# A change to a kernel

A Trainium2 kernel in raw Bass for eight cores. Each change is traced through the code before it is run; then its result is given, and at the end why.

## The inputs

From the reference program:

~~~python
kernel_name = 'mk_seq_preln_d1_jaxref_1024_d74f6b'
def setup_inputs(seed: int = 0):
    np.random.seed(seed)
    _w = jnp.asarray
    def _L0_attn_setup():
        import math
        import jax, jax.numpy as jnp
        import numpy as np
        HEADS = 16
        REL_WINDOW = 128
        key = jax.random.key(seed)
        k1, k2, k3, k4, k5 = jax.random.split(key, 5)
        b, s, d = (2, 2048, 1024)
        hd = d // HEADS
        R = 2 * REL_WINDOW + 1
        return {'x': jax.random.normal(k1, (b, s, d), dtype=jnp.float32), 'Wqkv': jax.random.normal(k2, (3 * d, d), dtype=jnp.float32) * (1.0 / math.sqrt(d)), 'bqkv': jax.random.normal(k3, (3 * d,), dtype=jnp.float32) * 0.02, 'Wr': jax.random.normal(k4, (R, hd), dtype=jnp.float32) * (1.0 / math.sqrt(hd)), 'br': jax.random.normal(k5, (R,), dtype=jnp.float32) * 0.02}
    _L0_attn_in = _L0_attn_setup()
    def _L0_ffn_setup():
        import jax, jax.numpy as jnp
        import numpy as np
        H_DIM, E_DIM = (1024, 512)
        N_SHARED, N_ROUTED, TOP_K = (2, 16, 4)
        B, S = (4, 2048)
        key = jax.random.key(seed)
        ks = jax.random.split(key, 6)
        sc = 1.0 / np.sqrt(H_DIM)
        ec = 1.0 / np.sqrt(E_DIM)
        return {'x': jax.random.normal(ks[0], (B, S, H_DIM), dtype=jnp.float32), 'shared_up': jax.random.uniform(ks[1], (N_SHARED, E_DIM, H_DIM), jnp.float32, -sc, sc), 'shared_down': jax.random.uniform(ks[2], (N_SHARED, H_DIM, E_DIM), jnp.float32, -ec, ec), 'routed_up': jax.random.uniform(ks[3], (N_ROUTED, E_DIM, H_DIM), jnp.float32, -sc, sc), 'routed_down': jax.random.uniform(ks[4], (N_ROUTED, H_DIM, E_DIM), jnp.float32, -ec, ec), 'router_w': jax.random.uniform(ks[5], (N_ROUTED, H_DIM), jnp.float32, -sc, sc)}
    _L0_ffn_in = _L0_ffn_setup()
    _d = {
        "L0_attn_x": _L0_attn_in["x"],
        "L0_attn_Wqkv": _L0_attn_in["Wqkv"],
        "L0_attn_bqkv": _L0_attn_in["bqkv"],
        "L0_attn_Wr": _L0_attn_in["Wr"],
        "L0_attn_br": _L0_attn_in["br"],
        "L0_ffn_shared_up": _L0_ffn_in["shared_up"],
        "L0_ffn_shared_down": _L0_ffn_in["shared_down"],
        "L0_ffn_routed_up": _L0_ffn_in["routed_up"],
        "L0_ffn_routed_down": _L0_ffn_in["routed_down"],
        "L0_ffn_router_w": _L0_ffn_in["router_w"],
    }
    _x0 = _d["L0_attn_x"]
    _d["L0_attn_x"] = jax.random.normal(jax.random.fold_in(jax.random.key(seed), 1), (4, 4096, 1024), dtype=_x0.dtype)
    del _x0
    return _d
~~~

## The kernel

This version passes the check below. Parts that the changes do not touch are left out, as marked.

~~~python
import contextlib
import numpy as np
import ml_dtypes
import concourse.bass as bass
import concourse.mybir as mybir
from concourse.bass_utils import run_bass_kernel_spmd
F32 = mybir.dt.float32
BF16 = mybir.dt.bfloat16
AF = mybir.ActivationFunctionType
ALU = mybir.AluOpType
AX = mybir.AxisListType
BF = ml_dtypes.bfloat16
H, HD, D, S, NQ = 16, 64, 1024, 4096, 2048
NKC, NQT, NE, ED = 32, 16, 18, 512
NG = 32
EPS = 1e-5
MSLACK = 24.0
VR, VL, VO, VB = 0, 1, 2, 3
def band_piece(kc, qt):
    p = (kc if kc != 31 else -1) - qt + 1
    return p if 0 <= p < 3 else None
BAND = (20, 22, 24, 26, 28, 30)
def kc_at(c):
    q4, i = 4 * (c // NKC % 4), c % NKC
    if i in BAND:
        return (q4 - 1 + BAND.index(i)) % NKC
    return (q4 + 5 + i - sum(b < i for b in BAND)) % NKC
def rp_step(g, j):
    return (2 if g == 0 else 22 if g == 1 else (g - 1) * NKC + 13) + 2 * j
def score_banks():
    qk, rp, had, k = {}, {}, [None] * 3, 0
    for c in range(NG * NKC):
        n = 3 if c < (NG - 1) * NKC else 2
        k = k % n
        qk[c] = (k, had[k])
        had[k] = ("exp", c)
        k += 1
        for g in (0, c // NKC + 1):
            for j in range(4):
                if g < NG and rp_step(g, j) == c:
                    k = k % n
                    rp[g, j] = (k, had[k])
                    had[k] = ("rp", g, j)
                    k += 1
    return qk, rp, had[2]
def up_at(th, e, i):
    if e < 2:
        return th * 144 + i // 4 * 8 + e * 4 + i % 4
    return th * 144 + e * 8 + i
def down_at(th, e, i):
    if e < 2:
        return th * 288 + i // 8 * 16 + e * 8 + i % 8
    return th * 288 + e * 16 + i
def q_spans(qblk, kc):
    out = []
    for j in range(4):
        qt = qblk * 4 + j
        if band_piece(kc, qt) is not None:
            v = VB
        elif kc >= 16:
            v = VO
        else:
            v = VR if kc > qt else VL
        if out and out[-1][2] == v:
            out[-1][1] = j + 1
        else:
            out.append([j, j + 1, v])
    return out
def build_program():
    nc = bass.Bass("TRN2", target_bir_lowering=False)
    es = contextlib.ExitStack()
    din = lambda n, s, dt=F32: nc.dram_tensor(n, s, dt, kind="ExternalInput")
# ... lines 73 to 84 left out
    out_d = nc.dram_tensor("out", [D, NQ], F32, kind="ExternalOutput")
    k_hbm = nc.dram_tensor("k_hbm", [8, 128, S], BF16)
    q_hbm = nc.dram_tensor("q_hbm", [8, 128, NQ], BF16)
    v_hbm = nc.dram_tensor("v_hbm", [NKC, 128, D], BF16)
    e_hbm = nc.dram_tensor("e_hbm", [2, 64, NQ], BF16)
    gate_hbm = nc.dram_tensor("gate_hbm", [2, 16, 1024], BF16)
    rp_hbm = nc.dram_tensor("rp_hbm", [2, 8, 128, 512], BF16)
    sbt = lambda n, s, dt: es.enter_context(nc.sbuf_tensor(n, s, dt))
    x_own = sbt("x_own", [128, 16384], F32)
    big1 = sbt("big1", [128, 24576], BF16)
    f32s = sbt("f32s", [128, 8192], F32)
# ... lines 96 to 113 left out
    wrt_sb = sbt("wrt_sb", [128, 128], BF16)
    rowbf = sbt("rowbf", [128, 2048], BF16)
    X_B = bass.AP(x_own, 0, [[16384, 128], [1, 16384]]).bitcast(BF16)
    B1_F = bass.AP(big1, 0, [[24576, 128], [1, 24576]]).bitcast(F32)
    F32S_B = bass.AP(f32s, 0, [[8192, 128], [1, 8192]]).bitcast(BF16)
    wq, wk, wv = [X_B[:, i * 8192:(i + 1) * 8192] for i in range(3)]
    xslab = [x_own[:, 12288:16384], B1_F[:, 4096:8192]]
    xlnsl = [big3[:, 0:4096], big3[:, 4096:8192], big1[:, 0:4096]]
    T1 = f32c[:, 0:1024]
# ... lines 123 to 128 left out
    vstage = [F32S_B[:, 6144 + i * 1024:7168 + i * 1024] for i in range(2)]
    xsq = [F32S_B[:, 8192 + i * 512:8704 + i * 512] for i in range(2)]
    ebf = F32S_B[0:64, 8192:12288]
    kaug = [[big1[:, (b * 2 + hh) * 4096:(b * 2 + hh + 1) * 4096] for hh in range(2)]
            for b in range(2)]
    qaug = [[big1[:, 16384 + (b * 2 + hh) * 2048:16384 + (b * 2 + hh + 1) * 2048]
             for hh in range(2)] for b in range(2)]
    vaug = [F32S_B[:, b * 6144:(b + 1) * 6144] for b in range(2)]
    rpsb = F32S_B[:, 12288:16384]
    pos = [big3[:, b * 3072:(b + 1) * 3072] for b in range(2)]
    pch = [bfc[:, i * 1024:(i + 1) * 1024] for i in range(4)]
    osb = [edgt[:, 0:512], edgt[:, 512:1024]]
    rec = edgt[:, 1024:1536]
    onm = edgt[:, 1536:2048]
    ptmp = f32c[:, 0:128]
    xln2 = [big1[:, 0:8192], big1[:, 8192:16384]]
    act = [big3[:, 0:4096], big3[:, 4096:8192]]
    wup = [F32S_B[:, 0:4096], F32S_B[:, 12288:16384]]
    wdn = [big1[:, 16384:20480], F32S_B[:, 6144:10240]]
    gateT = [big1[0:16, 20480:21504], big1[0:16, 21504:22528]]
    gbc = [bfc[:, 0:1024], bfc[:, 1024:2048]]
    route = bass.AP(bfc, 0, [[4096, 128], [1, 4096]]).bitcast(F32)[:, 1024:2048]
    W0, W1, W2, KEEP = [route[:, i * 128:(i + 1) * 128].rearrange("p (t e) -> p t e", t=8)
                        for i in range(4)]
    MX, SM = route[:, 512:520], route[:, 520:528]
# ... lines 154 to 156 left out
    BC2e = [f32c[:, 1536:2048] if blk == 1 else f32c[:, 3584:4096] for blk in range(4)]
    xsqe = [rowbf[:, i * 512:(i + 1) * 512] for i in range(4)]
    SP = [es.enter_context(nc.psum_tensor("SP0", [128, 1024], F32)),
          es.enter_context(nc.psum_tensor("SP1", [128, 1024], F32))]
    OA = es.enter_context(nc.psum_tensor("OA", [128, 512], F32))
    OB = es.enter_context(nc.psum_tensor("OB", [128, 512], F32))
    SP.append(es.enter_context(nc.psum_tensor("SP2", [128, 1024], F32)))
    PP = [SP[2][:, 0:512], SP[2][:, 512:1024]]
    qk_bank, rp_bank, st_had = score_banks()
    OO = [OA, OB]
    VP = SP[0]
    UP = [SP[0][:, 0:512], SP[0][:, 512:1024]]
    DN = [SP[1][:, 0:512], SP[1][:, 512:1024], OA[:, :], OB[:, :]]
    NRM = SP[1][0:64, 0:512]
    EDP = SP[1][0:64, 512:1024]
    def sems(names):
        return [es.enter_context(nc.semaphore(n)) for n in names.split()]
    d_const, d_w, d_wk, d_wq, d_wv, d_br, d_xo, d_e = sems(
        "d_const d_w d_wk d_wq d_wv d_br d_xo d_e")
    d_x = sems("d_x0 d_x1")
    d_vst = sems("d_vst0 d_vst1")
# ... lines 178 to 185 left out
    d_v = sems("d_v0 d_v1")
    d_va = sems("d_va0 d_va1 d_va2")
    d_q = sems("d_q0 d_q1")
    d_er = sems("d_er0 d_er1")
    d_pos = sems("d_pos0 d_pos1")
    d_rpw, t_rp, v_rp, v_patch = sems("d_rpw t_rp v_rp v_patch")
    t_qk, s_exp, t_pv, t_oa, v_oa, v_ob, v_epf = sems("t_qk s_exp t_pv t_oa v_oa v_ob v_epf")
    d_wrt, d_gst, d_out = sems("d_wrt d_gst d_out")
    d_gb = sems("d_gb0 d_gb1")
    d_wu = sems("d_wu0 d_wu1")
    d_wd = sems("d_wd0 d_wd1")
    v_c2, v_q2, s_c2, s_q2, t_s2, v_st2, v_var2, s_rs2, v_x2 = sems(
        "v_c2 v_q2 s_c2 s_q2 t_s2 v_st2 v_var2 s_rs2 v_x2")
    t_lg, v_lg, s_ex, v_g, t_gt, v_gt = sems("t_lg v_lg s_ex v_g t_gt v_gt")
    t_u, s_u, v_ac, t_d, v_d = sems("t_u s_u v_ac t_d v_d")
    pr_base = [16 * s if s < 4 else 64 + 8 * (s - 4) for s in range(9)]
    def sync_x(E, s_i):
        E.dma_start(out=xslab[s_i % 2].rearrange("p (c q) -> p c q", c=8),
                    in_=bass.AP(xT, s_i * 512, [[S, 128], [128 * S, 8], [1, 512]])
                    ).then_inc(d_x[s_i % 2], 16)
    def sync_q_rows(E, g):
        b, ch, q0 = g % 2, g // 4, (g % 4) * 512
        for hh in range(2):
            E.dma_start(out=qaug[b][hh][0:64, :].rearrange("p (v q) -> p v q", v=4),
                        in_=bass.AP(q_hbm, (ch * 128 + hh * 64) * NQ + q0,
                                    [[NQ, 64], [0, 4], [1, 512]])).then_inc(d_q[b], 16)
    def sync_e_store(E, blk):
        E.wait_ge(v_e, blk + 1)
        E.dma_start(out=bass.AP(e_hbm, blk * 512, [[NQ, 64], [64 * NQ, 2], [1, 512]]),
                    in_=ebf.rearrange("p (n q) -> p n q", n=2)[:, :, blk * 512:(blk + 1) * 512]
                    ).then_inc(d_e, 16)
    def sync_e_rows(E, g):
        b, ch, q0 = g % 2, g // 4, (g % 4) * 512
        E.wait_ge(d_e, 16 * min(g + 1, 4))
        for hh in range(2):
            E.dma_start(out=qaug[b][hh][64:66, :].rearrange("p (v q) -> p v q", v=4),
                        in_=bass.AP(e_hbm, (ch * 2 + hh) * NQ + q0,
                                    [[64 * NQ, 2], [16 * NQ, 4], [1, 512]])
                        ).then_inc(d_er[b], 16)
    def sync_pos(E, g):
        b = g % 2
        E.wait_ge(v_rp, 8 * (g + 1))
        E.dma_start(out=bass.AP(rp_hbm, b * 8 * 128 * 512,
                                [[512, 128], [128 * 512, 8], [1, 512]]),
                    in_=rpsb.rearrange("p (n r) -> p n r", n=8)).then_inc(d_rpw, 16)
        E.wait_ge(d_rpw, 16 * (g + 1))
        E.dma_start(out=pos[b].rearrange("p (n k) -> p n k", n=8),
                    in_=bass.AP(rp_hbm, b * 8 * 128 * 512 + 128,
                                [[511, 128], [128 * 512, 8], [1, 384]])
                    ).then_inc(d_pos[b], 16)
    def sync_x_own(E, c):
        if c:
            E.wait_ge(d_xo, 16 * c)
        E.dma_start(out=x_own[:, c * 2048:(c + 1) * 2048],
                    in_=xT.ap()[c * 128:(c + 1) * 128, 0:2048]).then_inc(d_xo, 16)
    def sync_gates(E, th):
        E.wait_ge(v_gt, 2 * (th + 1))
        E.dma_start(out=gate_hbm.ap()[th], in_=gateT[th]).then_inc(d_gst, 16)
        E.wait_ge(d_gst, 16 * (th + 1))
        for r_i in range(th * 16, th * 16 + 16):
            if r_i >= 2:
                E.wait_ge(v_ac, 8 * (r_i - 1))
            E.dma_start(out=gbc[r_i % 2], in_=bass.AP(gate_hbm, r_i * 1024, [[0, 128], [1, 1024]])
                        ).then_inc(d_gb[r_i % 2], 16)
    def sync_program(E):
        sync_x(E, 0)
        for dst, s in ((iden_bf[:, :], iden_i.ap()), (iota_sb[:, :], iota_i.ap()),
# ... lines 253 to 257 left out
                       (f32c[0:1, 3072:3584], brpad_i.ap())):
            E.dma_start(out=dst, in_=s).then_inc(d_const, 16)
        sync_x(E, 1)
        E.wait_ge(v_rows0, 1)
        E.dma_start(out=wraug[66:67, :], in_=rowbf[0:1, 1024:1536]).then_inc(d_br, 16)
        E.dma_start(out=wraug[67:68, :], in_=rowbf[0:1, 1536:2048]).then_inc(d_br, 16)
        E.wait_ge(v_xln, 1)
        sync_x(E, 2)
        for s_i in range(8):
# ... lines 267 to 276 left out
            for tc in range(4):
                kc = s_i * 4 + tc
                if s_i == 7 and tc == 2:
                    sync_e_store(E, 0)
                E.wait_ge(v_v, 2 * kc + 2)
                E.dma_start(out=v_hbm.ap()[kc], in_=vstage[kc % 2]).then_inc(d_vst[kc % 2], 16)
                if tc == 2 and s_i + 3 < 8:
                    E.wait_ge(v_xln, s_i + 2)
# ... lines 285 to 297 left out
        for i in range(4):
            E.wait_ge(d_kst[i], 16 * 24)
        for g in range(1, NG - 1):
            E.wait_ge(t_qk, NKC * g)
            sync_q_rows(E, g + 1)
            sync_e_rows(E, g + 1)
# ... lines 304 to 306 left out
        for th in range(2):
            if th == 0:
                sync_gates(E, 0)
            for i in range(16):
# ... lines 311 to 313 left out
                E.dma_start(out=out_d.ap()[c * 128:(c + 1) * 128, q0:q0 + 512],
                            in_=x_own[:, c * 2048 + q0:c * 2048 + q0 + 512]).then_inc(d_out, 16)
            if th == 0:
                sync_gates(E, 1)
        E.wait_ge(d_out, 16 * 32)
    def gpsimd_k_load(E, ch):
        for hh in range(2):
            E.dma_start(out=kaug[ch % 2][hh][0:64, :],
                        in_=k_hbm.ap()[ch, hh * 64:(hh + 1) * 64, :]).then_inc(d_k[ch % 2], 16)
    def gpsimd_v_load(E, ch, lo, hi, sem):
        va = vaug[ch % 2].rearrange("p (k c) -> p k c", c=192)
        for hh in range(2):
            E.dma_start(out=va[:, lo:hi, hh * 128:hh * 128 + 64],
                        in_=bass.AP(v_hbm, lo * 128 * D + ch * 128 + hh * 64,
                                    [[D, 128], [128 * D, hi - lo], [1, 64]])
                        ).then_inc(sem, 16)
    def gpsimd_program(E):
        E.dma_start(out=wraug[0:64, :], in_=wrpadT.ap()).then_inc(d_w, 16)
        E.dma_start(out=wedge[:, :].rearrange("p (f c) -> p f c", f=8),
                    in_=wedge_i.ap()).then_inc(d_w, 16)
        E.dma_start(out=wrt_sb[:, :].rearrange("p (c r) -> p c r", c=8),
                    in_=bass.AP(wrtT, 0, [[16, 128], [128 * 16, 8], [1, 16]])).then_inc(d_wrt, 16)
        for dst, src, sem in ((wk, wkT, d_wk), (wq, wqT, d_wq), (wv, wvT, d_wv)):
            for c in range(8):
                E.dma_start(out=dst[:, c * 1024:(c + 1) * 1024],
                            in_=src.ap()[c * 128:(c + 1) * 128, :]).then_inc(sem, 16)
        E.memset(big1[64:68, 16384:24576], 1.0)
# ... lines 341 to 344 left out
        E.wait_ge(d_vst[1], 16 * 8)
        gpsimd_v_load(E, 0, 0, 16, d_va[0])
        E.wait_ge(t_v, 48)
        E.memset(big1[64:66, 0:8192], 1.0)
# ... lines 349 to 353 left out
        E.wait_ge(d_vst[1], 16 * 14)
        gpsimd_v_load(E, 0, 16, 28, d_va[1])
        E.wait_ge(d_kst[0], 16 * 23)
        gpsimd_k_load(E, 0)
        E.wait_ge(d_vst[0], 16 * 16)
        E.wait_ge(d_vst[1], 16 * 16)
        gpsimd_v_load(E, 0, 28, 32, d_va[2])
        for i in range(4):
            E.wait_ge(d_kst[i], 16 * 24)
        E.wait_ge(d_e, 64)
        E.memset(vaug[1].rearrange("p (k c) -> p k c", c=192)[:, :, 64:128], 1.0)
        E.drain().then_inc(p_ones, 1)
        for ch in range(1, 8):
            if ch >= 2:
                E.wait_ge(t_pv, 4 * NKC * (ch - 1))
            gpsimd_k_load(E, ch)
            gpsimd_v_load(E, ch, 0, 32, d_v[ch % 2])
        for th in range(2):
            for e in range(NE):
                n = th * NE + e
                if n == 0:
                    E.wait_ge(t_pv, 28 * NKC)
                elif n == 1:
                    E.wait_ge(d_rpw, 16 * NG)
                    E.wait_ge(v_patch, 16)
                else:
                    E.wait_ge(t_u, up_at((n - 2) // NE, (n - 2) % NE, 7) + 1)
                E.dma_start(out=wup[e % 2].rearrange("p (c q) -> p c q", c=8),
                            in_=bass.AP(wupT, e * D * ED, [[ED, 128], [128 * ED, 8], [1, ED]])
                            ).then_inc(d_wu[e % 2], 16)
                if n == 0:
                    E.wait_ge(t_qk, 31 * NKC)
                elif n == 1:
                    E.wait_ge(t_pv, NG * NKC)
                else:
                    E.wait_ge(t_d, down_at((n - 2) // NE, (n - 2) % NE, 15) + 1)
                E.dma_start(out=wdn[e % 2].rearrange("p (c q) -> p c q", c=4),
                            in_=bass.AP(wdnT, e * D * ED, [[D, 128], [128 * D, 4], [1, D]])
                            ).then_inc(d_wd[e % 2], 16)
    def mm(E, dst, lhsT, rhs, start, stop):
        return E.matmul(dst, lhsT, rhs, start=start, stop=stop, skip_group_check=True)
    def tensor_norms(E, s_i, j):
        g = pr_base[s_i] + j
# ... lines 397 to 411 left out
    def tensor_stats(E, s_i, c):
        n = s_i * 8 + c
        if c == 0 and s_i:
            E.wait_ge(v_st, s_i)
        E.wait_ge(s_cast, n + 1)
        mm(E, OA[:, :], mean_bf[:, :], xlnsl[s_i % 3][:, c * 512:(c + 1) * 512], c == 0, c == 7)
        E.wait_ge(s_sq, n + 1)
        mm(E, OB[:, :], mean_bf[:, :], xsq[c % 2], c == 0, c == 7).then_inc(t_sq, 1)
    def tensor_bank(E, had):
        if had is not None and had[0] == "exp":
            E.wait_ge(s_exp, had[1] + 1)
        elif had is not None:
            E.wait_ge(v_rp, had[1] * 8 + had[2] * 2 + 2)
    def tensor_rp(E, g, jr):
        k, had = rp_bank[g, jr]
        tensor_bank(E, had)
        for r in (2 * jr, 2 * jr + 1):
            j = r % 4
            mm(E, SP[k][:, r % 2 * 512:r % 2 * 512 + 257],
               qaug[g % 2][r // 4][0:68, VB * 512 + j * 128:VB * 512 + (j + 1) * 128],
               wraug[0:68, 128:385], True, True).then_inc(t_rp, 1)
    def tensor_qk(E, c):
        g, kc = c // NKC, kc_at(c)
        b, qblk = g % 2, g % 4
        spans = q_spans(qblk, kc)
        k, had = qk_bank[c]
        tensor_bank(E, had)
        for hh in range(2):
            k_t = kaug[(g // 4) % 2][hh][0:66, kc * 128:(kc + 1) * 128]
            bank = SP[k][:, hh * 512:(hh + 1) * 512]
            for lo, hi, v in spans:
                r = mm(E, bank[:, lo * 128:hi * 128], k_t,
                       qaug[b][hh][0:66, v * 512 + lo * 128:v * 512 + hi * 128],
                       True, v != VB)
                if v == VB:
                    for j in range(lo, hi):
                        col = (hh * 4 + j) * 384 + band_piece(kc, qblk * 4 + j) * 128
                        r = mm(E, bank[:, j * 128:(j + 1) * 128], pos[b][:, col:col + 128],
                               iden_bf[:, :], False, j == hi - 1)
        r.then_inc(t_qk, 1)
    def tensor_pv(E, c):
        g, i, kc = c // NKC, c % NKC, kc_at(c)
        E.wait_ge(s_exp, c + 1)
        ch = g // 4
        va = vaug[ch % 2]
        if c < NKC and kc in (5, 16, 31):
            E.wait_ge(d_va[(5, 16, 31).index(kc)], 32)
        if c % (4 * NKC) == 0 and ch:
            E.wait_ge(d_v[ch % 2], 32 * ((ch + 1) // 2))
        for hh in range(2):
            if i == 0 and g:
                E.wait_ge(v_oa if hh == 0 else v_ob, g)
            r = mm(E, OO[hh][:, :], va[:, kc * 192 + hh * 64:kc * 192 + hh * 64 + 128],
                   pch[c % 4][:, hh * 512:(hh + 1) * 512], i == 0, i == NKC - 1)
            if hh == 0 and i == NKC - 1:
                r.then_inc(t_oa, 1)
        r.then_inc(t_pv, 1)
    def tensor_stats2(E, blk, c):
        n = blk * 8 + c
        E.wait_ge(v_c2 if blk < 2 else s_c2, n % 16 + 1)
        mm(E, PP[0], mean_bf[:, :],
           xln2[blk // 2][:, c * 1024 + blk % 2 * 512:c * 1024 + blk % 2 * 512 + 512],
           c == 0, c == 7)
        E.wait_ge(v_q2 if blk < 2 else s_q2, n % 16 + 1)
        mm(E, PP[1], mean_bf[:, :], xsqe[c % 4], c == 0, c == 7).then_inc(t_s2, 1)
    def tensor_logits(E, th):
        for tc in range(8):
            for dc in range(8):
                r = mm(E, PP[0][:, tc * 16:(tc + 1) * 16],
                       xln2[th][:, dc * 1024 + tc * 128:dc * 1024 + (tc + 1) * 128],
                       wrt_sb[:, dc * 16:(dc + 1) * 16], dc == 0, dc == 7)
        r.then_inc(t_lg, 1)
    def tensor_gates(E, th):
        E.wait_ge(v_g, th + 1)
        for tc in range(8):
            r = mm(E, PP[tc // 4][0:16, tc % 4 * 128:(tc % 4 + 1) * 128],
                   scb[:, tc * 16:(tc + 1) * 16], iden_bf[:, :], True, True)
        r.then_inc(t_gt, 1)
    def tensor_up(E, th, e, i):
        ec, jp = (i % 4, i // 4) if e < 2 else (i // 2, i % 2)
        n, u = th * NE + e, up_at(th, e, i)
        if i == 0:
            E.wait_ge(d_wu[e % 2], 16 * (n // 2 + 1))
        if u >= 2:
            E.wait_ge(s_u, u - 1)
        for dc in range(8):
            r = mm(E, UP[u % 2], wup[e % 2][:, dc * 512 + ec * 128:dc * 512 + (ec + 1) * 128],
                   xln2[th][:, dc * 1024 + jp * 512:dc * 1024 + (jp + 1) * 512],
                   dc == 0, dc == 7)
        r.then_inc(t_u, 1)
    def tensor_down(E, th, e, i):
# ... lines 503 to 510 left out
        if d == 2:
            E.wait_ge(v_oa, NG)
            E.wait_ge(v_ob, NG)
        if d >= 4:
            E.wait_ge(v_d, d - 3)
# ... lines 516 to 520 left out
    def tensor_program(E):
        E.wait_ge(v_rows0, 1)
        for jp in range(2):
            mm(E, VP[:, jp * 512:(jp + 1) * 512], ones_bf[0:1, :],
               rowbf[0:1, jp * 512:(jp + 1) * 512], True, True)
        mm(E, PP[0][0:64, :], ones_bf[0:1, 0:64], rowbf[0:1, 1024:1536], True, True)
        E.wait_ge(v_wr2, 1)
        mm(E, PP[1][0:64, :], ones_bf[0:64, 0:64], sqr[0][0:64, :],
# ... lines 529 to 532 left out
        for s_i in range(8):
# ... lines 534 to 575 left out
        E.wait_ge(s_pr, 96)
        E.wait_ge(v_nk, 8)
        E.wait_ge(d_br, 32)
        for c in range(NG * NKC):
            g, i, kc = c // NKC, c % NKC, kc_at(c)
            qblk, ch = g % 4, g // 4
            if i == 0:
                E.wait_ge(d_q[g % 2], 32 * (g // 2 + 1))
                E.wait_ge(d_er[g % 2], 32 * (g // 2 + 1))
                if qblk == 0:
                    E.wait_ge(p_ones, 2 if ch == 0 else 4)
                    E.wait_ge(d_k[ch % 2], 32 * (ch // 2 + 1))
            if i == BAND[0]:
                E.wait_ge(d_pos[g % 2], 16 * (g // 2 + 1))
            if qblk == 0 and kc == 31:
                E.wait_ge(v_patch, 2 * ch + 1)
            if qblk == 3 and kc == 16:
                E.wait_ge(v_patch, 2 * ch + 2)
            tensor_qk(E, c)
            for gr in (0, g + 1):
                for jr in range(4):
                    if gr < NG and c == rp_step(gr, jr):
                        if jr == 0:
                            E.wait_ge(d_q[gr % 2], 32 * (gr // 2 + 1))
                            E.wait_ge(d_er[gr % 2], 32 * (gr // 2 + 1))
                        tensor_rp(E, gr, jr)
            if g == NG - 1 and 2 <= i < 10:
                if i == 2:
                    tensor_bank(E, st_had)
                tensor_stats2(E, 0, i - 2)
            if g == NG - 1 and 17 <= i < 25:
                if i == 17:
                    E.wait_ge(v_st2, 1)
                tensor_stats2(E, 1, i - 17)
            if c >= 3 and not (g and i == 3):
                if g and i == 4:
                    tensor_pv(E, c - 4)
                tensor_pv(E, c - 3)
        for c in range(NG * NKC - 3, NG * NKC):
            tensor_pv(E, c)
        for th in range(2):
# ... lines 617 to 660 left out
        for i in range(16):
            tensor_down(E, 1, NE - 1, i)
    def vector_rp(E, g):
        for r in range(8):
            n = g * 8 + r
            E.wait_ge(t_rp, n + 1)
            if r == 0 and g:
                E.wait_ge(d_rpw, 16 * g)
            lg = SP[rp_bank[g, r // 2][0]][:, r % 2 * 512:r % 2 * 512 + 257]
            E.tensor_copy(rpsb[:, r * 512 + 128:r * 512 + 385], lg)
            E.tensor_copy(rpsb[:, r * 512:r * 512 + 128], lg[:, 0:1].to_broadcast([128, 128]))
            E.tensor_copy(rpsb[:, r * 512 + 385:(r + 1) * 512],
                          lg[:, 256:257].to_broadcast([128, 127]))
            E.drain().then_inc(v_rp, 1)
    def vector_patch(E, g):
        if g % 4 in (0, 3):
            j, p, ecol, col = (0, 0, 384, 0) if g % 4 == 0 else (3, 2, 128, 1)
            E.drain()
            for hh in range(2):
                E.tensor_copy(scal[:, 24 + hh:25 + hh],
                              rpsb[:, (hh * 4 + j) * 512 + ecol:(hh * 4 + j) * 512 + ecol + 1])
            E.drain()
            E.wait_ge(d_pos[g % 2], 16 * (g // 2 + 1))
            for hh in range(2):
                at = (hh * 4 + j) * 384 + p * 128
                E.tensor_scalar(ptmp, pos[g % 2][:, at:at + 128], scal[:, 24 + hh:25 + hh],
                                nbr[:, col:col + 1], ALU.subtract, ALU.mult)
                E.drain()
                E.tensor_scalar(pos[g % 2][:, at:at + 128], ptmp, scal[:, 24 + hh:25 + hh],
                                None, ALU.add)
                E.drain()
            E.drain().then_inc(v_patch, 1)
    def vector_ln(E, s_i, k):
        b = s_i % 2
        if k == 0:
            E.wait_ge(t_sq, (s_i + 1) * 8)
            E.tensor_copy(BC1, OA[:, :])
            E.drain()
            E.tensor_mul(BC2, BC1, BC1)
            E.drain()
        elif k == 1:
            E.tensor_sub(BC2, OB[:, :], BC2)
            E.drain().then_inc(v_st, 1)
            E.tensor_scalar(BC2, BC2, 1.0, EPS, ALU.mult, ALU.add)
            E.drain()
        elif k == 2:
            E.reciprocal(BC2[:, 0:256], BC2[:, 0:256])
        elif k == 3:
            E.reciprocal(BC2[:, 256:512], BC2[:, 256:512])
            E.drain().then_inc(v_var, 1)
        else:
            c = (k - 4) // 2 * 2
            t3 = T1.rearrange("p (c q) -> p c q", c=2)
            if k % 2 == 0:
                E.tensor_sub(t3, xslab[b][:, c * 512:(c + 2) * 512].rearrange(
                    "p (c q) -> p c q", c=2), BC1.unsqueeze(1).to_broadcast([128, 2, 512]))
                E.drain()
            else:
                if k == 5:
                    E.wait_ge(s_rs, s_i + 1)
                E.tensor_mul(xlnsl[s_i % 3][:, c * 512:(c + 2) * 512].rearrange(
                    "p (c q) -> p c q", c=2), t3, BC2.unsqueeze(1).to_broadcast([128, 2, 512]))
                E.drain()
                if k == 11:
                    E.drain().then_inc(v_xln, 1)
    def vector_bias_rows(E, blk, steps=range(4)):
        lo, hi = blk * 512, (blk + 1) * 512
        ET = f32c[0:64, lo:hi]
        for k in steps:
            if k == 0:
                E.tensor_scalar(ET, sqn[:, lo:hi], scal[0:64, 18:19], scal[0:64, 5:6],
                                ALU.mult, ALU.add)
                E.drain()
            elif k == 1:
                E.tensor_sub(ET, edg[:, lo:hi], ET)
                E.drain()
            elif k == 2:
                E.tensor_copy(ebf[:, lo:hi], ET)
                E.drain()
            else:
                E.tensor_sub(ebf[:, 2048 + lo:2048 + hi], ET, ebf[:, lo:hi])
                E.drain().then_inc(v_e, 1)
    def vector_finish(E, g):
        E.reciprocal(rec[0:64, :], osb[0][64:128, :])
        E.reciprocal(rec[64:128, :], osb[1][0:64, :])
        E.drain()
        E.tensor_mul(onm[0:64, :], osb[0][0:64, :], rec[0:64, :])
        E.tensor_mul(onm[64:128, :], osb[1][64:128, :], rec[64:128, :])
        E.drain()
        if g % 4 == 0:
            E.wait_ge(d_xo, 16 * (g // 4 + 1))
        dst = x_own[:, (g // 4) * 2048 + (g % 4) * 512:(g // 4) * 2048 + (g % 4) * 512 + 512]
        E.tensor_add(dst, dst, onm)
        E.drain().then_inc(v_epf, 1)
    def vector_out(E, g):
        E.wait_ge(t_oa, g + 1)
        E.tensor_copy(osb[0], OA[:, :]).then_inc(v_oa, 1)
        E.wait_ge(t_pv, NKC * (g + 1))
        E.tensor_copy(osb[1], OB[:, :]).then_inc(v_ob, 1)
        E.drain()
    def vector_cast2(E, blk, lo, hi):
        for c in range(lo, hi):
            n = blk * 8 + c
            x_c = x_own[:, c * 2048 + blk * 512:c * 2048 + (blk + 1) * 512]
            E.tensor_copy(xln2[0][:, c * 1024 + blk * 512:c * 1024 + (blk + 1) * 512],
                          x_c).then_inc(v_c2, 1)
            if n >= 4:
                E.wait_ge(t_s2, n - 3)
            E.tensor_mul(xsqe[c % 4], x_c, x_c).then_inc(v_q2, 1)
    def vector_ln2(E, blk, k):
        if k == 0:
            E.wait_ge(t_s2, (blk + 1) * 8)
            E.tensor_copy(BC1e[blk], PP[0])
            E.drain()
            E.tensor_mul(BC2e[blk], BC1e[blk], BC1e[blk])
            E.drain()
        elif k == 1:
            E.tensor_sub(BC2e[blk], PP[1], BC2e[blk])
            E.drain().then_inc(v_st2, 1)
            E.tensor_scalar(BC2e[blk], BC2e[blk], 1.0, EPS, ALU.mult, ALU.add)
            E.drain()
        elif k == 2:
            E.reciprocal(BC2e[blk][:, 0:256], BC2e[blk][:, 0:256])
        elif k == 3:
            E.reciprocal(BC2e[blk][:, 256:512], BC2e[blk][:, 256:512])
            E.drain().then_inc(v_var2, 1)
        else:
            c = (k - 4) // 2 * 2
            t3 = T1e.rearrange("p (c q) -> p c q", c=2)
            x3 = x_own[:, :].rearrange("p (c q) -> p c q", c=8)
            o3 = xln2[blk // 2].rearrange("p (c q) -> p c q", c=8)
            if k % 2 == 0:
                E.tensor_sub(t3, x3[:, c:c + 2, blk * 512:(blk + 1) * 512],
                             BC1e[blk].unsqueeze(1).to_broadcast([128, 2, 512]))
                E.drain()
            else:
                if k == 5:
                    E.wait_ge(s_rs2, blk + 1)
                E.tensor_mul(o3[:, c:c + 2, blk % 2 * 512:blk % 2 * 512 + 512], t3,
                             BC2e[blk].unsqueeze(1).to_broadcast([128, 2, 512]))
                E.drain()
                if k == 11:
                    E.drain().then_inc(v_x2, 1)
    def vector_route(E, th, k):
        wide = lambda a: a.unsqueeze(2).to_broadcast([128, 8, 16])
        if k == 0:
# ... lines 807 to 811 left out
            E.drain().then_inc(v_lg, 1)
        elif k == 1:
            E.wait_ge(s_ex, th + 1)
            E.reduce_sum(SM, W1, axis=AX.X)
            E.drain()
            E.reciprocal(MX, SM)
            E.drain()
            E.tensor_mul(W1, W1, wide(MX))
# ... lines 820 to 822 left out
            E.drain()
        elif k < 6:
            E.reduce_max(MX, W0, axis=AX.X)
            E.drain()
# ... lines 827 to 844 left out
    def vector_gateT(E, th):
        E.wait_ge(t_gt, th + 1)
        for jp in range(2):
            E.tensor_copy(gateT[th][:, jp * 512:(jp + 1) * 512],
                          PP[jp][0:16, :]).then_inc(v_gt, 1)
    def vector_act(E, th, e, i):
        ec, jp = i // 2, i % 2
        n, r_i = th * NE + e, th * 16 + e - 2
        if i == 0:
            E.wait_ge(d_gb[r_i % 2], 16 * (r_i // 2 + 1))
            if n >= 2:
                E.wait_ge(t_d, down_at((n - 2) // NE, (n - 2) % NE, 15) + 1)
        E.wait_ge(s_u, up_at(th, e, i) + 1)
        E.tensor_mul(act[e % 2][:, ec * 1024 + jp * 512:ec * 1024 + (jp + 1) * 512],
                     gel[(r_i * 8 + i) % 4], gbc[r_i % 2][:, jp * 512:(jp + 1) * 512]
                     ).then_inc(v_ac, 1)
    def vector_down(E, th, e, i):
        hc, jp = (i % 8, i // 8) if e < 2 else (i // 2, i % 2)
        d = down_at(th, e, i)
        at = hc * 2048 + th * 1024 + jp * 512
        E.wait_ge(t_d, d + 1)
        E.tensor_add(x_own[:, at:at + 512], x_own[:, at:at + 512], DN[d % 4]).then_inc(v_d, 1)
    def vector_program(E):
        E.wait_ge(d_const, 9 * 16)
# ... lines 869 to 871 left out
        E.tensor_scalar(bk8_sb[:, :], bk8_sb[:, :], 0.125, None, ALU.mult)
        E.tensor_copy(rowbf[0:1, 0:1024], f32c[0:1, 2048:3072])
        E.tensor_copy(rowbf[0:1, 1024:1536], f32c[0:1, 3072:3584])
        E.drain()
        E.tensor_sub(rowbf[0:1, 1536:2048], f32c[0:1, 3072:3584], rowbf[0:1, 1024:1536])
        E.drain().then_inc(v_rows0, 1)
        E.wait_ge(d_w, 32)
# ... lines 879 to 895 left out
        for s_i in range(8):
            n_g = pr_base[s_i + 1] - pr_base[s_i]
            for u in range(n_g + 8):
# ... lines 899 to 917 left out
                    if g >= 4:
                        E.wait_ge(t_nrm, g - 3)
                    E.tensor_mul(sqr[g % 4], kst[g % 4], kst[g % 4]).then_inc(v_sqp, 1)
                else:
                    h = u - n_g
                    kc, jp = s_i * 4 + h // 2, h % 2
                    E.wait_ge(t_v, s_i * 8 + h + 1)
                    if kc >= 2:
                        E.wait_ge(d_vst[kc % 2], 16 * (kc // 2))
                    E.tensor_add(vstage[kc % 2][:, jp * 512:(jp + 1) * 512],
                                 VP[:, jp * 512:(jp + 1) * 512],
                                 bVbc[:, jp * 512:(jp + 1) * 512]).then_inc(v_v, 1)
                if s_i == 7 and 11 <= u < 15:
                    vector_bias_rows(E, 0, [u - 11])
                k = u - 9 if s_i == 0 else u
                if s_i + 1 < 8 and 0 <= k < 12:
                    vector_ln(E, s_i + 1, k)
        vector_bias_rows(E, 1)
        vector_rp(E, 0)
        vector_bias_rows(E, 2)
        vector_bias_rows(E, 3)
        for g in range(NG - 2):
            if g == 0:
                vector_patch(E, 0)
            vector_rp(E, g + 1)
            vector_patch(E, g + 1)
            vector_out(E, g)
            vector_finish(E, g)
        vector_rp(E, NG - 1)
        E.wait_ge(t_qk, 28 * NKC)
        vector_cast2(E, 0, 0, 4)
        vector_out(E, NG - 2)
        vector_cast2(E, 0, 4, 8)
        for k in range(4):
            vector_ln2(E, 0, k)
        vector_patch(E, NG - 1)
        vector_cast2(E, 1, 0, 8)
        for k in range(4, 12):
            vector_ln2(E, 0, k)
        for k in range(4):
            vector_ln2(E, 1, k)
        vector_finish(E, NG - 2)
        vector_out(E, NG - 1)
        for k in range(4, 12):
            vector_ln2(E, 1, k)
        for th in range(2):
            if th:
                for i in range(16):
                    vector_down(E, 0, NE - 1, i)
            for e in range(2):
                for i in range(8):
                    vector_down(E, th, e, i)
            if th == 0:
                for k in range(7):
                    vector_route(E, 0, k)
            for i in range(8, 16):
                vector_down(E, th, 0, i)
            if th == 0:
                vector_gateT(E, 0)
            for i in range(8, 16):
                vector_down(E, th, 1, i)
            for e in range(2, NE):
                for i in range(8):
                    vector_act(E, th, e, i)
                    if th == 0 and i % 2:
                        if e in (6, 7, 8):
                            vector_ln2(E, 2, (e - 6) * 4 + i // 2)
                        if e in (10, 11, 12):
                            vector_ln2(E, 3, (e - 10) * 4 + i // 2)
                        if e in (14, 15) and (e - 14) * 4 + i // 2 < 7:
                            vector_route(E, 1, (e - 14) * 4 + i // 2)
                if th == 0 and e == NE - 1:
                    vector_gateT(E, 1)
                if th == 0 and e == 2:
                    vector_finish(E, NG - 1)
                if e > 2:
                    for i in range(16):
# ... lines 995 to 997 left out
    def scalar_stats(E, s_i, c):
        n = s_i * 8 + c
        if c == 0:
            E.wait_ge(d_x[s_i % 2], 16 * (s_i // 2 + 1))
            if s_i >= 3:
                E.wait_ge(t_v, 8 * (s_i - 2))
        x_c = xslab[s_i % 2][:, c * 512:(c + 1) * 512]
        E.copy(xlnsl[s_i % 3][:, c * 512:(c + 1) * 512], x_c).then_inc(s_cast, 1)
        if n >= 2:
            E.wait_ge(t_sq, n - 1)
        E.square(xsq[c % 2], x_c).then_inc(s_sq, 1)
    def scalar_rstd(E, s_i):
        E.wait_ge(v_var, s_i + 1)
        E.sqrt(BC2, BC2).then_inc(s_rs, 1)
    def scalar_cast2(E, blk):
        for c in range(8):
            n = blk * 8 + c
            x_c = x_own[:, c * 2048 + blk * 512:c * 2048 + (blk + 1) * 512]
            E.copy(xln2[1][:, c * 1024 + blk % 2 * 512:c * 1024 + blk % 2 * 512 + 512],
                   x_c).then_inc(s_c2, 1)
            E.wait_ge(t_s2, n - 3)
            E.square(xsqe[c % 4], x_c).then_inc(s_q2, 1)
    def scalar_rstd2(E, blk):
        E.wait_ge(v_var2, blk + 1)
        E.sqrt(BC2e[blk], BC2e[blk]).then_inc(s_rs2, 1)
    def scalar_route(E, th):
        E.wait_ge(v_lg, th + 1)
        E.activation(W1, W0, AF.Exp).then_inc(s_ex, 1)
    def scalar_gelu(E, th, e, i):
        ec, jp = (i % 4, i // 4) if e < 2 else (i // 2, i % 2)
        n, u = th * NE + e, up_at(th, e, i)
        E.wait_ge(t_u, u + 1)
        if e < 2:
            if n >= 2 and i == 0:
                E.wait_ge(t_d, down_at((n - 2) // NE, (n - 2) % NE, 15) + 1)
            dst = act[e % 2][:, ec * 1024 + jp * 512:ec * 1024 + (jp + 1) * 512]
        else:
            at = (th * 16 + e - 2) * 8 + i
            if at >= 4:
                E.wait_ge(v_ac, at - 3)
            dst = gel[at % 4]
        E.activation(dst, UP[u % 2], AF.Gelu).then_inc(s_u, 1)
    def scalar_program(E):
        E.wait_ge(v_mx, 1)
# ... lines 1042 to 1046 left out
        for s_i in range(8):
# ... lines 1048 to 1070 left out
                    E.wait_ge(t_nrm, pr_base[s_i] + 16)
                    E.sqrt(sqn[:, s_i * 512:(s_i + 1) * 512], NRM).then_inc(s_nq, 1)
        E.wait_ge(v_km, 1)
        E.sqrt(scal[0:64, 17:18], scal[0:64, 16:17]).then_inc(s_km, 1)
        E.activation(scal[0:1, 20:21], ones_bf[0:1, 0:1], AF.Exp)
        for c in range(NG * NKC):
            E.wait_ge(t_qk, c + 1)
            if c >= 4:
                E.wait_ge(t_pv, c - 3)
            E.activation(pch[c % 4], SP[qk_bank[c][0]][:, :], AF.Exp).then_inc(s_exp, 1)
            if c == (NG - 1) * NKC + 17:
                scalar_rstd2(E, 0)
        scalar_rstd2(E, 1)
        for th in range(2):
            for i in range(4):
                scalar_gelu(E, th, 0, i)
            for i in range(4):
                scalar_gelu(E, th, 1, i)
            if th == 0:
                scalar_route(E, 0)
            for e in range(2):
                for i in range(4, 8):
                    scalar_gelu(E, th, e, i)
            for e in range(2, NE):
                if th == 0 and e in (7, 11):
                    scalar_rstd2(E, 2 if e == 7 else 3)
                for i in range(8):
                    scalar_gelu(E, th, e, i)
                    if th == 0 and e == 14 and i == 4:
# ... lines 1100 to 1108 left out
    es.close()
    return nc
_CACHE = {}
def _prep_core_inputs(inputs, c):
# ... lines 1113 to 1115 left out
    if key not in _CACHE:
        Wqkv = np.asarray(inputs["L0_attn_Wqkv"]).reshape(16, 3, 64, 1024)
        WQ = Wqkv[:, 0].reshape(1024, 1024)
        WK = Wqkv[:, 1].reshape(1024, 1024)
        WV = Wqkv[:, 2].reshape(1024, 1024)
# ... lines 1121 to 1168 left out
    d.update(xT=xTc, wedge=wedge, bedge=bedge, nbr=nbr)
    return d
_NC = None
def kernel(**inputs):
    global _NC
    in_maps = [_prep_core_inputs(inputs, c) for c in range(8)]
    if _NC is None:
        _NC = build_program()
# ... lines 1177 to 1185 left out
~~~

## The check

Each version is built for the chip and then run in the instruction-level simulator with its race detector on. The run must end, and the outputs must be finite and agree with the reference within bounds. A version can fail by a data race, a semaphore race, a deadlock, NaN or inf, wrong values, a read of memory that it has not written, or a refusal by the build. The simulator fills memory that was never written with NaN and refuses most reads of bytes that still belong to an earlier tile. The race detector takes semaphore waits and drains, with what follows from them, as order. Queue order serves between TensorE's matmuls and transposes, except in the row-tile case below; on another engine it does not order a compute instruction's write after an earlier compute instruction's read, whatever the distance. It also counts as data races, when nothing orders them, two engines on one PSUM bank and 32-partition quadrant, reads included; two matmuls from different row tiles of one tiling mode into one bank and quadrant; and two Pool instructions in which different Q7 cores both read or both write the same 16 partitions, the cores being counted from each operand's start partition. A wait on an engine's compute instruction covers its earlier compute instructions. Most reads of SBUF or PSUM bytes last written under another tensor's name are refused, padding included.

## Change 1, to the kernel above

~~~diff
--- before.py
+++ after.py
@@ -19,14 +19,15 @@
 def band_piece(kc, qt):
     p = (kc if kc != 31 else -1) - qt + 1
     return p if 0 <= p < 3 else None
-BAND = (20, 22, 24, 26, 28, 30)
+def band_steps(g):
+    return (26, 27, 28, 29, 30, 31) if g == 0 else (12, 13, 14, 20, 22, 30)
 def kc_at(c):
-    q4, i = 4 * (c // NKC % 4), c % NKC
-    if i in BAND:
-        return (q4 - 1 + BAND.index(i)) % NKC
-    return (q4 + 5 + i - sum(b < i for b in BAND)) % NKC
+    q4, i, band = 4 * (c // NKC % 4), c % NKC, band_steps(c // NKC)
+    if i in band:
+        return (q4 - 1 + band.index(i)) % NKC
+    return (q4 + 5 + i - sum(b < i for b in band)) % NKC
 def rp_step(g, j):
-    return (2 if g == 0 else 22 if g == 1 else (g - 1) * NKC + 13) + 2 * j
+    return (3 * j if g == 0 else 12 + 3 * j if g == 1 else (g - 1) * NKC + (14, 17, 21, 24)[j])
 def score_banks():
     qk, rp, had, k = {}, {}, [None] * 3, 0
     for c in range(NG * NKC):
@@ -138,6 +139,8 @@
     pos = [big3[:, b * 3072:(b + 1) * 3072] for b in range(2)]
     pch = [bfc[:, i * 1024:(i + 1) * 1024] for i in range(4)]
     osb = [edgt[:, 0:512], edgt[:, 512:1024]]
+    ROW_F = bass.AP(rowbf, 0, [[2048, 128], [1, 2048]]).bitcast(F32)
+    osb_last = [ROW_F[:, 0:512], ROW_F[:, 512:1024]]
     rec = edgt[:, 1024:1536]
     onm = edgt[:, 1536:2048]
     ptmp = f32c[:, 0:128]
@@ -364,8 +367,7 @@
         E.memset(vaug[1].rearrange("p (k c) -> p k c", c=192)[:, :, 64:128], 1.0)
         E.drain().then_inc(p_ones, 1)
         for ch in range(1, 8):
-            if ch >= 2:
-                E.wait_ge(t_pv, 4 * NKC * (ch - 1))
+            E.wait_ge(t_pv, max(4 * (ch - 1), 1) * NKC)
             gpsimd_k_load(E, ch)
             gpsimd_v_load(E, ch, 0, 32, d_v[ch % 2])
         for th in range(2):
@@ -585,7 +587,7 @@
                 if qblk == 0:
                     E.wait_ge(p_ones, 2 if ch == 0 else 4)
                     E.wait_ge(d_k[ch % 2], 32 * (ch // 2 + 1))
-            if i == BAND[0]:
+            if i == band_steps(g)[0]:
                 E.wait_ge(d_pos[g % 2], 16 * (g // 2 + 1))
             if qblk == 0 and kc == 31:
                 E.wait_ge(v_patch, 2 * ch + 1)
@@ -672,14 +674,17 @@
             E.tensor_copy(rpsb[:, r * 512 + 385:(r + 1) * 512],
                           lg[:, 256:257].to_broadcast([128, 127]))
             E.drain().then_inc(v_rp, 1)
-    def vector_patch(E, g):
+    def vector_edges(E, g):
         if g % 4 in (0, 3):
-            j, p, ecol, col = (0, 0, 384, 0) if g % 4 == 0 else (3, 2, 128, 1)
+            j, ecol = (0, 384) if g % 4 == 0 else (3, 128)
             E.drain()
             for hh in range(2):
                 E.tensor_copy(scal[:, 24 + hh:25 + hh],
                               rpsb[:, (hh * 4 + j) * 512 + ecol:(hh * 4 + j) * 512 + ecol + 1])
             E.drain()
+    def vector_patch(E, g):
+        if g % 4 in (0, 3):
+            j, p, col = (0, 0, 0) if g % 4 == 0 else (3, 2, 1)
             E.wait_ge(d_pos[g % 2], 16 * (g // 2 + 1))
             for hh in range(2):
                 at = (hh * 4 + j) * 384 + p * 128
@@ -740,23 +745,32 @@
             else:
                 E.tensor_sub(ebf[:, 2048 + lo:2048 + hi], ET, ebf[:, lo:hi])
                 E.drain().then_inc(v_e, 1)
-    def vector_finish(E, g):
-        E.reciprocal(rec[0:64, :], osb[0][64:128, :])
-        E.reciprocal(rec[64:128, :], osb[1][0:64, :])
-        E.drain()
-        E.tensor_mul(onm[0:64, :], osb[0][0:64, :], rec[0:64, :])
-        E.tensor_mul(onm[64:128, :], osb[1][64:128, :], rec[64:128, :])
-        E.drain()
-        if g % 4 == 0:
-            E.wait_ge(d_xo, 16 * (g // 4 + 1))
-        dst = x_own[:, (g // 4) * 2048 + (g % 4) * 512:(g // 4) * 2048 + (g % 4) * 512 + 512]
-        E.tensor_add(dst, dst, onm)
-        E.drain().then_inc(v_epf, 1)
+    def vector_finish(E, g, steps=range(4)):
+        o = osb if g < NG - 1 else osb_last
+        for k in steps:
+            if k == 0:
+                E.reciprocal(rec[0:64, :], o[0][64:128, :])
+            elif k == 1:
+                E.reciprocal(rec[64:128, :], o[1][0:64, :])
+                E.drain()
+            elif k == 2:
+                E.tensor_mul(onm[0:64, :], o[0][0:64, :], rec[0:64, :])
+                E.tensor_mul(onm[64:128, :], o[1][64:128, :], rec[64:128, :])
+                E.drain()
+            else:
+                if g % 4 == 0:
+                    E.wait_ge(d_xo, 16 * (g // 4 + 1))
+                at = (g // 4) * 2048 + (g % 4) * 512
+                E.tensor_add(x_own[:, at:at + 512], x_own[:, at:at + 512], onm)
+                E.drain().then_inc(v_epf, 1)
     def vector_out(E, g):
+        o = osb if g < NG - 1 else osb_last
         E.wait_ge(t_oa, g + 1)
-        E.tensor_copy(osb[0], OA[:, :]).then_inc(v_oa, 1)
+        if g == NG - 1:
+            E.wait_ge(t_s2, 16)
+        E.tensor_copy(o[0], OA[:, :]).then_inc(v_oa, 1)
         E.wait_ge(t_pv, NKC * (g + 1))
-        E.tensor_copy(osb[1], OB[:, :]).then_inc(v_ob, 1)
+        E.tensor_copy(o[1], OB[:, :]).then_inc(v_ob, 1)
         E.drain()
     def vector_cast2(E, blk, lo, hi):
         for c in range(lo, hi):
@@ -927,23 +941,27 @@
                     E.tensor_add(vstage[kc % 2][:, jp * 512:(jp + 1) * 512],
                                  VP[:, jp * 512:(jp + 1) * 512],
                                  bVbc[:, jp * 512:(jp + 1) * 512]).then_inc(v_v, 1)
-                if s_i == 7 and 11 <= u < 15:
-                    vector_bias_rows(E, 0, [u - 11])
+                if s_i == 7 and 11 <= u < 14:
+                    vector_bias_rows(E, 0, ([0], [1, 2], [3])[u - 11])
                 k = u - 9 if s_i == 0 else u
                 if s_i + 1 < 8 and 0 <= k < 12:
                     vector_ln(E, s_i + 1, k)
         vector_bias_rows(E, 1)
         vector_rp(E, 0)
+        vector_edges(E, 0)
         vector_bias_rows(E, 2)
         vector_bias_rows(E, 3)
         for g in range(NG - 2):
+            vector_rp(E, g + 1)
             if g == 0:
                 vector_patch(E, 0)
-            vector_rp(E, g + 1)
+            vector_edges(E, g + 1)
+            vector_out(E, g)
+            vector_finish(E, g, [0, 1])
             vector_patch(E, g + 1)
-            vector_out(E, g)
-            vector_finish(E, g)
+            vector_finish(E, g, [2, 3])
         vector_rp(E, NG - 1)
+        vector_edges(E, NG - 1)
         E.wait_ge(t_qk, 28 * NKC)
         vector_cast2(E, 0, 0, 4)
         vector_out(E, NG - 2)
@@ -954,11 +972,8 @@
         vector_cast2(E, 1, 0, 8)
         for k in range(4, 12):
             vector_ln2(E, 0, k)
-        for k in range(4):
-            vector_ln2(E, 1, k)
-        vector_finish(E, NG - 2)
         vector_out(E, NG - 1)
-        for k in range(4, 12):
+        for k in range(12):
             vector_ln2(E, 1, k)
         for th in range(2):
             if th:
@@ -979,6 +994,8 @@
             for e in range(2, NE):
                 for i in range(8):
                     vector_act(E, th, e, i)
+                    if th == 0 and e == 3 and i % 2:
+                        vector_finish(E, NG - 2, [i // 2])
                     if th == 0 and i % 2:
                         if e in (6, 7, 8):
                             vector_ln2(E, 2, (e - 6) * 4 + i // 2)
@@ -1010,6 +1027,7 @@
         E.wait_ge(v_var, s_i + 1)
         E.sqrt(BC2, BC2).then_inc(s_rs, 1)
     def scalar_cast2(E, blk):
+        E.wait_ge(v_epf, NG)
         for c in range(8):
             n = blk * 8 + c
             x_c = x_own[:, c * 2048 + blk * 512:c * 2048 + (blk + 1) * 512]
@@ -1080,10 +1098,11 @@
             E.activation(pch[c % 4], SP[qk_bank[c][0]][:, :], AF.Exp).then_inc(s_exp, 1)
             if c == (NG - 1) * NKC + 17:
                 scalar_rstd2(E, 0)
-        scalar_rstd2(E, 1)
         for th in range(2):
             for i in range(4):
                 scalar_gelu(E, th, 0, i)
+            if th == 0:
+                scalar_rstd2(E, 1)
             for i in range(4):
                 scalar_gelu(E, th, 1, i)
             if th == 0:
~~~

### Trace

1. The diff, in order.
 - `band_steps(g)` replaces `BAND`: steps 26..31 for g = 0, otherwise 12, 13, 14, 20, 22, 30. `kc_at` follows it.
 - `rp_step` gives 0, 3, 6, 9 for g = 0; 12, 15, 18, 21 for g = 1; then 14, 17, 21, 24 of the group before. `score_banks` follows (SP0..SP2).
 - `ROW_F` and `osb_last` alias `rowbf` as F32.
 - The gpsimd loads for ch = 1 now wait on `t_pv` 32.
 - The tensor `d_pos` wait moves to `band_steps(g)[0]`.
 - `vector_patch` is split into `vector_edges` (scal 24:26) and the patch (pos).
 - `vector_finish` has steps; `vector_out` of group 31 uses `osb_last` after `t_s2` 16.
 - The bias-row steps of slab 7 are packed into three trips.
 - The vector order changes: finish(30) goes to th 0, e = 3, and ln2(1) follows out(31).
 - `scalar_cast2` waits `v_epf` 32; `scalar_rstd2(E, 1)` comes after four gelus.

2. Is `kc_at` still a permutation? For qblk 0, q4 = 0. In g = 0, i = 0..25 gives 5..30 and i = 26..31 gives 31, 0, 1, 2, 3, 4. In g = 4, i = 0..11 gives 5..16, 12..14 give 31, 0, 1, i = 15..19 give 17..21, 20 gives 2, 21 gives 22, 22 gives 3, 23..29 give 23..29, 30 gives 4 and 31 gives 30. All 32 chunks appear once. The six band chunks are q4 - 1..q4 + 4, matching `band_piece`, so waiting `d_pos` at the first band step precedes every read of `pos`.

3. Does any other wait depend on the order of chunks? `kc == 31` and `kc == 16` carry the `v_patch` waits, each guarding its own chunk, so they move with it. In `tensor_pv` there is another: `if c < NKC and kc in (5, 16, 31): E.wait_ge(d_va[(5, 16, 31).index(kc)], 32)`. Here one wait stands for a range. The loads are `gpsimd_v_load(E, 0, 0, 16, d_va[0])`, `(E, 0, 16, 28, d_va[1])` and `(E, 0, 28, 32, d_va[2])`.

4. The first group, by hand. c = 0 is kc 5: `d_va[0]` 32 is waited, covering 0..15. c = 11 is kc 16: `d_va[1]` 32, covering 16..27. c = 22 is kc 27, covered. c = 23 gives 0 + 5 + 23 - 0 = kc 28, whose columns 28·192.. of `vaug[0]` come from the third load. No wait fires, since 28 is not in (5, 16, 31). c = 24 is kc 29 and c = 25 is kc 30, likewise. Only c = 26, kc 31, waits `d_va[2]`.

5. The same count for the earlier code: band at 20 puts kc 31 at c = 20, then c = 21 is kc 25, c = 23 kc 26, c = 25 kc 27, c = 27 kc 28. There the wait on `d_va[2]` preceded kc 28..30. The new order inverts this.

6. Could something else order that DMA before `tensor_pv(E, 23)`? The group's start waits `p_ones` 2, `d_k[0]` 32, `d_q`, `d_er`. `gpsimd_k_load(E, 0)` is issued before the third v load, so `d_k[0]` does not follow it; and the Trainium skill's DMA page says two DMAs through one engine are not ordered, only the completion semaphore shows landing. The visible `p_ones` drain comes later on the Pool queue, and its value is 4, where group 0 waits only for 2. `d_e` and `d_kst` concern other transfers. `s_exp` 24 comes from scores, which read no V. The printed lines contain no other wait on `d_va[2]`. Part of the tensor program before the loop is left out; nothing printed suggests a wait there, as the wait in `tensor_pv` exists for this purpose. The DMA write of vaug chunks 28..30 and the PE read are therefore unordered.

7. Would the bytes be right in practice? Probably they have landed by c = 23, but the detector judges order, not luck. That makes a race on every schedule.

8. Remaining places. Bank rotation: `tensor_program` and `score_banks` both test (0, g + 1) against the same `rp_step` after the qk, so `had` agrees. In group 0, rp(0) at c = 0 sits after qk 0, with vector_rp(0) then releasing it. rp(1) at 12..21 needs vector_rp(0), `d_rpw` 16 and the bias rows, none of which wait on step 26. Patch 0 follows rp(1), whose last matmul is at c = 21, before the wait at c = 26, so no cycle.

9. `vector_edges(E, 0)` copies the edge value into scal 24:26 before rp(1) rewrites `rpsb`, with drains on both sides; edges(1) does nothing (1 % 4), so patch 0 keeps its values. In group g, patch(g + 1) follows out(g), which needs the PV of group g, issued by step 4 of group g + 1; the tensor meets the patch at step 12 at the earliest. No deadlock shows.

10. `osb_last` shares `rowbf` with `xsqe`. `t_s2` 16 closes the matmul reads of blocks 0 and 1, and the same tensor name is kept. The next writer, `scalar_cast2`, waits `v_epf` 32, reached only after finish(31) and finish(30). finish(30) ends after `vector_act(0, 3, 7)`, which needs gelu of e = 3. The call site of `scalar_cast2` is left out, so whether it lies after that gelu cannot be settled from the printed lines.

11. `osb` holding group 30 until e = 3 is safe from out(31), which now uses `rowbf`; x_own columns 1024..2047 are not touched by th 0 downs. The moved `scalar_rstd2(E, 1)` follows gelus that need only half 0, and `vector_ln2(E, 1, 5)` waits `s_rs2` 2, so it closes. The ch = 1 loads waiting `t_pv` 32 are met by group 0, before `d_k[1]` at group 4.

12. Weighing: the fault certain by the printed lines is the unguarded read of `vaug[0]` chunks 28..30 at c = 23..25, ahead of the `d_va[2]` wait at c = 26. The hidden call site of `scalar_cast2` is a lesser doubt and comes later. The forecast is that the race detector reports the third V load against the PV matmul of group 0.

Verdict before the run: it fails with a data race (chance of passing: 5 in 100).

### Result

The version failed with a data race.

~~~text
RaceCondition: Single-core race (core 0)
READ(f32s) without proper synchronization with prior op WRITE(f32s) that updates d_va2 to 16, but this READ only waited on d_va2 >= 0. The prior op is SDMA packets on SWDGE queue 0 (qPoolDynamic) engines 0,1,2,3,4,5,6,7,8,9,10,11,12,13,14,15 (#33 on engine 0).
Prior Instruction I-862 :  PL DMACopy out=[dt.bfloat16@f32s_set+5376:[[16384, 128], [192, 4], [1, 64]]] in=[dt.bfloat16@v_hbm_set+3670016:[[1024, 128], [131072, 4], [1, 64]]] queue=qPoolDynamic mode=Copy oob_is_err=True cce_op=AluOpType.bypass single_packet=False ant_dge_precooked=False  update:S[d_va2]+=16
Current Instruction I-3200 :  PE Matmult out=[dt.float32@OA_set:[[512, 128], [1, 512]]] in=[dt.bfloat16@bfc_set+3072:[[4096, 128], [1, 512]], dt.bfloat16@f32s_set+5376:[[16384, 128], [1, 128]]] start_tensor_calc=False stop_tensor_calc=False tile_size=(128, 128) tile_position=(0, 0) 
~~~

## Trying a fix

Steps 4 and 6 found this fault. The PE read at column 5376 = 28 * 192 of `vaug[0]` is `tensor_pv` at c = 23, kc 28; the Pool write is the third V load, which brings `d_va2` to 16, and the read waited for 0.

~~~diff
--- before.py
+++ after.py
@@ -457,6 +457,6 @@
         ch = g // 4
         va = vaug[ch % 2]
-        if c < NKC and kc in (5, 16, 31):
-            E.wait_ge(d_va[(5, 16, 31).index(kc)], 32)
+        if c < NKC and kc in (5, 16, 28):
+            E.wait_ge(d_va[(5, 16, 28).index(kc)], 32)
         if c % (4 * NKC) == 0 and ch:
             E.wait_ge(d_v[ch % 2], 32 * ((ch + 1) // 2))
~~~

In group 0 the loads' ranges are entered at kc 5, 16 and 28, so each full count of 32 now precedes every read of its range, chunks 31 and 0..4 included. The third load needs only stores made before attention, so no cycle appears. The remaining risk is a second fault that this race hid, chiefly the `v_epf` 32 wait in `scalar_cast2`, whose call site is left out; it likely follows the gelus of e = 3. Chance of passing: 85 in 100.

The patched version passed the check.

The run confirms that keying the third wait on kc 28 closes the race and that no second fault shows in the check; it was not run on a chip. The patch cures the fault; the PE queue now waits for that load before `tensor_pv` of step 23 instead of step 26. "brings `d_va2` to 16" fits only the hh 0 DMA; the load's two bring 32. "needs only stores" is too narrow: the Pool queue also passes `E.wait_ge(t_v, 48)`. The forecast's placing of `scalar_cast2` was a guess.

## Why change 1 failed

The deciding rule is from the Trainium skill's DMA page: only the full completion semaphore shows that the data has landed. Before the change the third load's wait stood at the first chunk of that load which group 0 used, so it ordered all the later ones. The message shows no other order, so on a chip PE could multiply stale bytes in place of V; how often it would was not measured.

The trace in hindsight. The forecast was right. Steps 3 and 4 decided it: a wait attached to one chunk but standing for a range, followed to the first chunk read without it. Step 5 recounts correctly why the old order was safe. Step 6 leaned on left-out lines of `tensor_program` for the absence of another wait, and the message bears it out. Step 10 left the call site of `scalar_cast2` open; the patched version passed, so the check finds neither a race nor a deadlock there, nor in the reordering of steps 8, 9 and 11. On a chip those remain not run.

To carry over. When a change reorders the chunks a loop consumes, check each wait keyed to one chunk that stands for a range loaded together: the wait must come before the first read of any chunk of that range in the new order.
